# A change to a kernel

A Trainium2 kernel in raw Bass. Each change is traced through the code before it is run; then its result is given, and at the end why.

## The inputs

From the reference program:

~~~python
kernel_name = 'mk_gnn_ffn_d2_gnn_r32_2df3e9'
~~~

The reference program's inputs, by name, type and shape:

~~~text
x: float32 [3125, 256]
src: int32 [53125]
dst: int32 [53125]
edge_weight1: float32 [53125, 1]
L0_gnn_Wq: float32 [256, 256]
L0_gnn_Wk: float32 [256, 256]
L0_gnn_Wv: float32 [256, 256]
L0_gnn_Wp: float32 [256, 256]
L0_gnn_bp: float32 [256]
L0_gnn_ln1_g: float32 [256]
L0_gnn_ln1_b: float32 [256]
L0_gnn_ln2_g: float32 [256]
L0_gnn_ln2_b: float32 [256]
L0_gnn_W1: float32 [256, 1024]
L0_gnn_b1: float32 [1024]
L0_gnn_W2: float32 [1024, 256]
L0_gnn_b2: float32 [256]
L0_ffn_router_w: float32 [8, 256]
L0_ffn_w1: float32 [8, 256, 256]
L0_ffn_b1: float32 [8, 256]
L0_ffn_w2: float32 [8, 256, 256]
L0_ffn_b2: float32 [8, 256]
L1_gnn_W0: float32 [256, 256]
L1_gnn_b0: float32 [256]
L1_gnn_g0: float32 [256]
L1_gnn_beta0: float32 [256]
L1_gnn_W1: float32 [256, 256]
L1_gnn_b1: float32 [256]
L1_gnn_g1: float32 [256]
L1_gnn_beta1: float32 [256]
L1_ffn_Wr: float32 [256, 8]
L1_ffn_br: float32 [8]
L1_ffn_ln_g: float32 [8, 256]
L1_ffn_ln_b: float32 [8, 256]
L1_ffn_W1: float32 [8, 256, 1024]
L1_ffn_b1: float32 [8, 1024]
L1_ffn_W2: float32 [8, 1024, 256]
L1_ffn_b2: float32 [8, 256]
~~~

## The kernel

This version passes the check below. Parts that the changes do not touch are left out, as marked.

~~~python
import math
import numpy as np
import concourse.bass as bass
from concourse import mybir
from contextlib import ExitStack
F32 = mybir.dt.float32
F16 = mybir.dt.float16
F32R = mybir.dt.float32r
I32 = mybir.dt.int32
U16 = mybir.dt.uint16
ALU = mybir.AluOpType
ACT = mybir.ActivationFunctionType
AX = mybir.AxisListType
ALL_MAX = bass.bass_isa.ReduceOp.max
P = 128
N = 3125
D = 256
KD = D // P
NT = -(-N // P)
E = 53125
ET = -(-E // P)
ETP = ET + 4
# ... lines 23 to 28 stand in the diff
NEXP, TOPK = 8, 2
BT = 256
NBLK = (N * TOPK + NEXP * (BT - 1)) // BT
NSLOT = NBLK * BT
NB = NBLK + 2
# ... lines 34 to 40 stand in the diff
QW = HEADS * (HD + 1)
KVW = QW + D
TCH = 4
WD = 32
NW = NT * P // WD
NQ = P // WD
QS = 832
HS = 2 * QS
CHUNK = 6
WITHIN = "a window's tiles lie within the edges"
# ... lines 51 to 54 left out
NO = NB + AHEAD + 2
UNIT_LO = (0, 4, 7, 10, 13, 16, 19, 22, NT)
UNITS = len(UNIT_LO) - 1
# ... lines 58 to 77 left out
F_GRPW = F_GRP + GK
# ... lines 79 to 99 left out
def edge_constants():
# ... lines 101 to 104 left out
    c[:, F_GRPW:F_GRPW + GK * NT] = np.tile(np.arange(NT), GK)
    c[:, F_KBASE:F_KBASE + NW] = P * np.arange(NW)
    return c
class Chain:
    def __init__(self, eng, sem):
        self.eng, self.sem, self.n = eng, sem, 0
    def __call__(self, ins):
        ins.then_inc(self.sem, 1)
        self.n += 1
        self.eng.wait_ge(self.sem, self.n)
def over_tiles(eng, step, count=NT):
# ... lines 116 to 141 left out
def wait_if(eng, sem, value):
    if not isinstance(value, int) or value > 0:
        eng.wait_ge(sem, value)
# ... lines 145 to 154 left out
        def _(pool):
            for lo, hi in runs:
                pool.sem_clear(range(lo, hi))
# ... lines 158 to 169 left out
        step = s.enter_context(nc.semaphore("ln_step" + tag))
        var_ready = s.enter_context(nc.semaphore("ln_var_ready" + tag))
        std_ready = s.enter_context(nc.semaphore("ln_std_ready" + tag))
        block = s.enter_context(nc.Block())
# ... lines 174 to 189 left out
        def _(act):
            act.wait_ge(var_ready, 1)
            act.activation(std, var, ACT.Sqrt, bias=k["EPSC"][:, 0:1]).then_inc(std_ready, 1)
def front(k):
# ... lines 194 to 196 left out
    HR = 4
    ident, ones = C[:, C_IDENT:C_IDENT + P], C[:, C_ONES:C_ONES + P]
    with ExitStack() as s:
        def sb(name, shape, dt=F32):
            return s.enter_context(nc.sbuf_tensor(name, shape, dt))
        def sem(name):
            return s.enter_context(nc.semaphore(name))
# ... lines 204 to 211 left out
        ge, both = sb("win_ge", [NW, ETP]), sb("win_both", [NW, ETP])
        last1, firstr = sb("last_plus1", [NW, 1]), sb("first_rev", [NW, 1])
        span, cnt = sb("win_span", [NT, 1]), sb("win_cnt", [NT, 1])
        spani, cnti = sb("win_span_i", [NT, 1], I32), sb("win_cnt_i", [NT, 1], I32)
        both2 = sb("win_rhs", [NT, 2, NT])
        ws = sb("win_start_cnt", [P, 2, NT])
        zero = sb("win_zero", [P, NT])
        cinc, base = sb("win_cinc", [P, NT]), sb("win_base", [P, NT])
# ... lines 220 to 225 stand in the diff
        hs = [sb(f"h_row{b}", [P, D]) for b in range(HR)]
        hT = [sb(f"hT{b}", [P, KD, P]) for b in range(2)]
        kv = [sb(f"kv_out{b}", [P, KVW]) for b in range(HR)]
# ... lines 229 to 231 left out
        count, countf, nought, smod, key = k["COUNT"], k["COUNTF"], k["NOUGHT"], k["SMOD"], k["KEY"]
# ... lines 233 to 243 left out
        table_ready, table_out, table_in = sem("table_ready"), sem("table_out"), sem("table_in")
        dst_in, nar_ready, nar_placed = sem("dst_in"), sem("nar_ready"), sem("nar_placed")
        step, zeroed = sem("group_step"), sem("zeroed")
# ... lines 247 to 251 left out
        block = s.enter_context(nc.Block())
        kv_rows = a["kv"].rearrange("(t p) d -> t p d", p=P)
        @block.sync
        def _(sp):
# ... lines 256 to 265 left out
            sp.dma_start(count[:], a["counting"]).then_inc(count_in, 16)
            def store(n):
                sp.wait_ge(kv_ready, n + 1)
                sp.dma_start(kv_rows[n], kv[n % HR][:]).then_inc(kv_stored[n % HR], 16)
            for n in range(12):
                store(n)
            sp.wait_ge(table_ready, 1)
            sp.dma_start(a["groups"].rearrange("(p g) -> p g", p=P),
# ... lines 274 to 284 stand in the diff
        def _(pool):
# ... lines 286 to 288 left out
            for b in range(HR):
                pool.memset(heads(kv[b][:, 0:QW])[:, :, HD:HD + 1], 1.0).then_inc(units_set, 1)
# ... lines 291 to 305 left out
        def _(dve):
# ... lines 307 to 380 left out
            dve.tensor_scalar(nrows[:, 0, :], ident[0:NW, 0:NW], nfirst[:, 0:1], None, ALU.mult).then_inc(nar_ready, 1)
            dve.tensor_scalar(nrows[:, 1, :], ident[0:NW, 0:NW], ncnt[:, 0:1], None, ALU.mult).then_inc(nar_ready, 1)
# ... lines 383 to 437 left out
            link(dve.tensor_tensor(big[:], k["CF"][:, F_GRPW:F_GRPW + GK * NT].rearrange("p (g w) -> p g w", w=NT),
                                   wv[:].unsqueeze(2).to_broadcast(wide), ALU.is_equal))
# ... lines 440 to 442 left out
            link(dve.tensor_reduce(tv[:], big[:], AX.X, ALU.add))
            link(dve.scalar_tensor_tensor(out=tv[:], in0=grp, scalar=float(GT), in1=tv[:],
                                          op0=ALU.mult, op1=ALU.add))
# ... lines 446 to 451 stand in the diff
            link(dve.tensor_scalar(k["GTURNS"][:], pairi[:], GTURN.bit_length() - 1, None, ALU.arith_shift_right))
# ... lines 453 to 457 left out
            for b in range(2):
                link(dve.tensor_tensor_scan(ninc[:, b, :], ntab[:, 1, b:NW:2], nzero[:, 0:NW // 2], 0.0, ALU.add,
# ... lines 460 to 572 left out
def table_values(nc, engine, table, lo, most):
    why = "the chip computed the table within these bounds"
    values = nc.values_load_multi_w_load_instructions(
        table[0:1, at(lo, len(most))], engines=[engine], min_val=0, max_val=max(most),
        skip_runtime_bounds_check_because=why)[1]
    return [nc.s_assert_within(v, 0, m, skip_runtime_bounds_check_because=why) for v, m in zip(values, most)]
def adjacency(k):
    nc, a, C = k["nc"], k["a"], k["C"]
    ENG = mybir.EngineType
    TURN = 4
    with ExitStack() as s:
        def sb(name, shape, dt=F32):
            return s.enter_context(nc.sbuf_tensor("adj_" + name, shape, dt))
        def sem(name):
            return s.enter_context(nc.semaphore("adj_" + name))
        count, countf, nought, smod, key = k["COUNT"], k["COUNTF"], k["NOUGHT"], k["SMOD"], k["KEY"]
# ... lines 589 to 592 left out
        step, summed, far_ready = sem("step"), sem("summed"), [sem(f"far_ready{b}") for b in range(2)]
# ... lines 594 to 604 left out
        block = s.enter_context(nc.Block())
# ... lines 606 to 609 left out
        def chunks_of(eng, kind, w):
            packed, = table_values(nc, kind, k["WTAB"], 2 * w, [GPACK * (ETP + 1) - 1])
# ... lines 612 to 616 left out
        def _(sp):
            for part in fills:
                sp.dma_start(part, k["R"][:, 0:part.shape[1], :]).then_inc(zeros_out, 16)
            def window(w, b, i):
                sp.wait_ge(evicted, w + 3)
                sp.dma_start(a["adj"][at(w)].rearrange("o q d s -> (o q d) s"), out[b][:]).then_inc(stored[b], 16)
            over_windows(sp, window)
            for b in range(TURN):
                sp.wait_ge(stored[b], 16 * (NW // TURN) + 16)
            sp.wait_ge(zeros_out, 16 * len(fills))
# ... lines 627 to 658 left out
            link(dve.tensor_scalar(k["MAXRUNS"][:], runs, k["FLAG"][0:1, 0:1], 1.0, ALU.mult, ALU.add))
        @block.gpsimd
        def _(pool):
            pool.partition_all_reduce(mostall[:], k["MOST"][:], P, ALL_MAX).then_inc(all_ready, 1)
            pool.memset(k["ACC"][:], 0.0)
            wide = [P, NT + 1, P]
            pool.tensor_tensor(k["WHERE"][:], C[:, C_IOTA:C_IOTA + P].unsqueeze(1).to_broadcast(wide),
                               C[:, C_WBASE:C_WBASE + NT + 1].unsqueeze(2).to_broadcast(wide), ALU.add)
# ... lines 667 to 690 left out
        def _(act):
# ... lines 692 to 694 left out
            def last_onehot(w, b):
                p = b % 2
                f, m, v0 = chunks_of(act, ENG.Activation, w)
                with act.Fori(0, m) as j:
                    t = nc.s_assert_within(f + CHUNK * j + CHUNK - 1, 0, ETP + CHUNK - 1,
                                           skip_runtime_bounds_check_because=WITHIN)
# ... lines 701 to 706 left out
            def evict(w, b, turn):
                act.wait_ge(stored[b], 16 * turn + 16)
                act.wait_ge(summed, w + 1)
                act.copy(out[b][:].rearrange("p (c s) -> p c s", c=2), pA[b % 2][:, :, 0:QS // 2]).then_inc(evicted, 1)
# ... lines 711 to 717 left out
            for w in range(NW - TURN, NW):
                if w + 1 < NW:
                    last_onehot(w + 1, (w + 1) % TURN)
                evict(w, w % TURN, w // TURN)
def normalise(eng, k, out, rows, n):
    return eng.tensor_scalar(out, rows, column(k["RSTD"], n), column(k["NMR"], n), ALU.mult, ALU.add)
def heads(ap):
# ... lines 725 to 730 stand in the diff
def attention_edges(k):
    nc, a, C, QX, ACC = k["nc"], k["a"], k["C"], k["QX"], k["ACC"]
    ident, where = C[:, C_IDENT:C_IDENT + P], k["WHERE"]
    ENG = mybir.EngineType
    RING = GTURN
    with ExitStack() as s:
        def sb(name, shape, dt=F32):
            return s.enter_context(nc.sbuf_tensor(name, shape, dt))
        def sem(name):
            return s.enter_context(nc.semaphore(name))
        kv = [sb(f"kv_pair{r}", [P, GT, KVW]) for r in range(RING)]
# ... lines 742 to 748 left out
        wv = [spare[:, GT * (P * RING + VWC * v):GT * (P * RING + VWC * (v + 1))].rearrange("p (j c) -> p j c", c=VWC)
# ... lines 750 to 758 left out
        sums_ready, acc_done, dist_ready = sem("pair_sums_ready"), sem("acc_done"), sem("dist_ready")
# ... lines 760 to 775 stand in the diff
                sp.dma_start(idx[r][:], a["src"][:, at(t, GT)]).then_inc(idx_in[r], 16)
# ... lines 777 to 783 stand in the diff
                for j in range(GT):
                    pool.indirect_dma_start(kv[r][:, j, :], None, a["kv"], bass.IndirectOffsetOnAxis(
                        ap=idx[r][:, j:j + 1], axis=0)).then_inc(kv_in[r], 16)
            over_pairs_of_tiles(pool, step)
        @block.vector
        def _(dve):
            def weigh(u, r):
                dve.wait_ge(exp_ready, u + 1)
                dve.tensor_tensor(wv[r % 4][:, :, 0:D].rearrange("p j (h c) -> p j h c", c=HD),
# ... lines 793 to 805 stand in the diff
                wait_if(dve, red_ready, u)
                dve.tensor_tensor(prod[:], kv[r][:, :, 0:QW], pQ[q][:, :, 0:QW], ALU.mult).then_inc(prod_ready, 1)
                if not (first and r == 0):
                    weigh(u - 1, (r - 1) % RING)
                dve.wait_ge(prod_ready, u + 1)
                wait_if(dve, exp_ready, u - 1)
# ... lines 812 to 831 stand in the diff
                                         bias=column(k["DST"], t + j))
                ins.then_inc(dist_ready, 1)
                act.wait_ge(dist_ready, u + 1)
                wait_if(act, sums_ready, u - 5)
                act.activation(oh[r][:], dist[q][:], ACT.Relu, bias=C[:, C_ONES:C_ONES + 1],
                               scale=-1.0).then_inc(oh_ready, 1)
            def copy_turned(u, q):
# ... lines 839 to 847 stand in the diff
                for j in range(GT):
# ... lines 849 to 862 stand in the diff
            def turn(u, r, q):
                pe.wait_ge(oh_ready, u + 1)
                wait_if(pe, oht_ready, u - 1)
# ... lines 866 to 873 stand in the diff
                    mm = pe.matmul(pQ[q][:, j, 0:QW], oht[q][:, j, :], QX[:, at(w), :].squeeze(1), start=True,
                                   stop=True)
                mm.then_inc(q_ready, 1)
            def sum_up(u, r, q, weighed):
                pe.wait_ge(wv_ready, weighed)
                pe.wait_ge(acc_done, u + 3)
# ... lines 880 to 897 stand in the diff
def attention_max(k):
# ... lines 899 to 901 left out
    with ExitStack() as s:
        def sb(name, shape, dt=F32):
            return s.enter_context(nc.sbuf_tensor("amax_" + name, shape, dt))
        def sem(name):
            return s.enter_context(nc.semaphore("amax_" + name))
        idx, kv = sb("idx", [P, 1], I32), sb("kv", [P, KVW])
# ... lines 908 to 914 left out
        idx_ready, tally, kv_in = sem("idx_ready"), sem("tally"), k["amax_kv_in"]
# ... lines 916 to 932 stand in the diff
                pool.wait_ge(idx_ready, v + 1)
                pool.sem_inc(tally, 1)
                pool.indirect_dma_start(kv[:], None, a["kv"], bass.IndirectOffsetOnAxis(
                    ap=idx[:, 0:1], axis=0)).then_inc(kv_in, 16)
            over_edge_tiles(pool, tile)
        @block.vector
        def _(dve):
            STEPS = 7
            def tile(v, g, j):
# ... lines 942 to 948 stand in the diff
                then(dve.tensor_scalar(pen[:], oh[:], -1.0, FAR, ALU.add, ALU.mult), 2)
# ... lines 950 to 953 left out
                then(dve.tensor_tensor(prod[:], kv[:, 0:QW], pQ[:, 0:QW], ALU.mult), 3)
# ... lines 955 to 972 left out
                              ALU.mult)
# ... lines 974 to 980 stand in the diff
                pe.matmul(pQ[:, 0:QW], oht[:], QX[:, at(w), :].squeeze(1), start=True, stop=True).then_inc(q_ready, 1)
                pe.wait_ge(cand_ready, v + 1)
                for h in range(HEADS):
                    mm = pe.transpose(pC[h // 4][:, h % 4, :], cand[:, h, :], ident)
                mm.then_inc(cand_turned, 1)
            over_edge_tiles(pe, tile)
# ... lines 987 to 990 left out
        def sb(name, shape, dt=F32):
            return s.enter_context(nc.sbuf_tensor(name, shape, dt))
        def sem(name):
            return s.enter_context(nc.semaphore(name))
# ... lines 995 to 1004 left out
        block = s.enter_context(nc.Block())
        @block.sync
        def _(sp):
            sp.dma_start(w[:], a["w_p"]).then_inc(w_in, 16)
            sp.dma_start(bp[:], a["rows0"][:, 0, :]).then_inc(w_in, 16)
# ... lines 1010 to 1020 left out
            def step(n, b, i, first, last):
                if not last:
                    divide(n + 2, b)
                dve.wait_ge(mm_done, n + 1)
                dve.scalar_tensor_tensor(out=part[b][:].unsqueeze(1), in0=X[:, at(n), :], scalar=column(k["RSTD"], n),
                                         in1=pO[b][:, 0:D].unsqueeze(1), op0=ALU.mult,
                                         op1=ALU.add).then_inc(part_ready, 1)
                if not first or b:
                    spread_of(n - 1)
                dve.wait_ge(part_ready, n + 1)
                dve.scalar_tensor_tensor(out=R[:, at(n), :], in0=part[b][:].unsqueeze(1), scalar=column(k["NMR"], n),
                                         in1=bp[:].unsqueeze(1), op0=ALU.add, op1=ALU.add).then_inc(r_ready, 1)
# ... lines 1033 to 1041 left out
        def _(pool):
            pool.tensor_copy(k["EDGES_IN"][:], ACC[:, 0:NT, VW])
        @block.scalar
        def _(act):
            def step(n, b, i, first, last):
                act.wait_ge(turned, n + 1)
                wait_if(act, mm_done, n - 1)
                act.copy(oT[b][:], pT[b][:, 0:KD, :]).then_inc(oT_ready, 1)
            over_tiles(act, step)
# ... lines 1051 to 1058 left out
            def step(n, b, i, first, last):
                if not last:
                    turn(n + 1, 1 - b)
                pe.wait_ge(oT_ready, n + 1)
                wait_if(pe, part_ready, n - 1)
                for c in range(KD):
                    mm = pe.matmul(pO[b][:, 0:D], oT[b][:, c, :], w[:, c, :], start=(c == 0), stop=(c == KD - 1))
                mm.then_inc(mm_done, 1)
# ... lines 1067 to 1069 left out
def ffn_blocks(k, ln2):
# ... lines 1071 to 1073 left out
    HC, BR = hidden // P, BT // P
# ... lines 1075 to 1081 left out
    EARLY = BR * HALF
    with ExitStack() as s:
        def sb(what, shape, dt=F32):
            return s.enter_context(nc.sbuf_tensor("ffn" + what, shape, dt))
        def sem(what):
            return s.enter_context(nc.semaphore("ffn" + what))
# ... lines 1088 to 1105 left out
        block = s.enter_context(nc.Block())
        @block.sync
        def _(sp):
            sp.dma_start(gb[:], a["rows0"][:, 1:3, :]).then_inc(gb_in, 16)
            sp.dma_start(pack[:], a["ffn"][0]).then_inc(pack_in, 16)
            sp.dma_start(ln2[:], a["rows0"][:, 3:5, :]).then_inc(ln2_in, 16)
        @block.gpsimd
        def _(pool):
            pool.wait_ge(ln2_in, 16)
            for lo in range(0, NT, 5):
                pool.tensor_tensor(X[:, lo:lo + 5, :], X[:, lo:lo + 5, :], ln2[:, 1:2, :].to_broadcast([P, 5, D]),
                                   ALU.add).then_inc(ln2_added, 1)
# ... lines 1118 to 1204 left out
            def step(j, b, i, first, last):
                if not first:
                    act.wait_ge(y_done, j - 1)
                for h in range(HC):
                    act.wait_ge(hidden_done, HC * j + h + 1)
                    act.activation(hid[b][:, h, :], pH[h % NH][:, 0:BT], ACT.Gelu,
                                   bias=pack[:, B1 + h:B1 + h + 1]).then_inc(gelu_done, 1)
# ... lines 1212 to 1261 left out
        def sem(name):
            return stack.enter_context(nc.semaphore(tag + name))
# ... lines 1264 to 1312 left out
        def sb(name, shape, dt=F32):
            return stack.enter_context(nc.sbuf_tensor("heavy_" + name, shape, dt))
# ... lines 1315 to 1319 left out
        self.step, self.flagged, self.counted, self.picked, self.summed = (
            stack.enter_context(nc.semaphore("heavy_" + what)) for what in
            ("step", "flagged", "counted", "picked", "summed"))
    def vector(self, dve):
        k, C = self.k, self.k["C"]
        link = Chain(dve, self.step)
# ... lines 1326 to 1373 left out
        block = s.enter_context(nc.Block())
        @block.sync
        def _(sp):
            logits.sync(sp)
        @block.tensor
        def _(pe):
            heavy.tensor(pe)
            logits.tensor(pe, x_ready)
        @block.scalar
        def _(act):
            for c, part in chunks_:
                for n in range(part.start, part.stop):
                    ins = act.activation(R[:, n, :], R[:, n, :], ACT.Identity, bias=k["NMR"][:, n:n + 1],
                                         scale=k["RSTD"][:, n:n + 1])
                ins.then_inc(normed, 1)
                logits.scalar(act, slice(4 * c, 4 * c + 4))
            for _, part in chunks_:
                logits.scalar(act, part)
            logits.finish(act)
        @block.vector
        def _(dve):
            heavy.vector(dve)
            link = Chain(dve, step_done)
            for c, part in chunks_:
                dve.wait_ge(normed, c + 1)
                link(dve.tensor_tensor(R[:, part, :], R[:, part, :],
                                       ln2[:, 0:1, :].to_broadcast([P, part.stop - part.start, D]), ALU.mult))
                dve.tensor_tensor(X[:, part, :], X[:, part, :], R[:, part, :], ALU.add).then_inc(x_ready, 1)
                dve.wait_ge(x_ready, c + 1)
                for n in range(part.start, part.stop):
                    dve.bn_stats(ST[:, n, :], X[:, n, :])
    finish_ln(k, "3")
def moe_route(k, layer):
# ... lines 1407 to 1410 left out
    with ExitStack() as s:
        def sb(name, shape, dt=F32):
            return s.enter_context(nc.sbuf_tensor(tag + name, shape, dt))
        def sem(name):
            return s.enter_context(nc.semaphore(tag + name))
# ... lines 1416 to 1418 left out
        m1, m2, rank, wsum = (sb(n, [P, NT]) for n in ("first", "second", "rank", "wsum"))
        member, cum, slot = sb("member", bytok), k["RUN"], sb("slot", byexp)
        before = sb("before", bytok)
        ends, adj, binc, cnt = k["ENDS"], k["ADJ"], k["BINC"], sb("cnt", [P, NEXP])
        blki, blk, nought = sb("blk_i", [P, NEXP], I32), sb("blk", [P, NEXP]), sb("zero", [P, NEXP])
        where = sb("where", [P, NT, TOPK])
        pairs = sb("pairs", [1, 1], I32)
# ... lines 1426 to 1430 left out
        block = s.enter_context(nc.Block())
        @block.sync
        def _(sp):
            if layer == 1:
                sp.dma_start(rbias[:], a["rbias1"]).then_inc(w_in, 16)
# ... lines 1436 to 1503 left out
        def _(act):
            act.wait_ge(diff_ready, 1)
            act.activation(prob[:], lg[:], ACT.Exp).then_inc(exp_ready, 1)
        @block.tensor
        def _(pe):
            pe.wait_ge(cnt_ready, 1)
            members = member[:].rearrange("p e t -> p (e t)")
            pe.matmul(pPre[:, 0:NEXP * NT], tri, members, start=True, stop=True)
            pe.matmul(pTot[:, 0:NEXP * NT], ones, members, start=True, stop=True).then_inc(sums_ready, 1)
# ... lines 1513 to 1516 left out
        std_ready, step = s.enter_context(nc.semaphore("std2_ready")), s.enter_context(nc.semaphore("ln2_step"))
        block = s.enter_context(nc.Block())
        @block.scalar
        def _(act):
            act.activation(std[:], k["RSTD2"][:], ACT.Sqrt, bias=k["EPSC"][:, 0:1]).then_inc(std_ready, 1)
        @block.vector
        def _(dve):
            link = Chain(dve, step)
            dve.wait_ge(std_ready, 1)
            link(dve.reciprocal(std[:], std[:]))
            link(dve.tensor_tensor(k["RSTD2"][:], k["RSTD"][:], std[:], ALU.mult))
            link(dve.tensor_tensor(k["NMR2"][:], k["NMR"][:], std[:], ALU.mult))
# ... lines 1529 to 1532 left out
        def sb(name, shape, dt=F32):
            return stack.enter_context(nc.sbuf_tensor(tag + name, shape, dt))
        self.limit, self.cut = sb("limit", [P, 1]), sb("cut", [P, 2, NEXP])
        self.edge, self.seen, self.count = sb("edge", [P, 2]), sb("seen", [P, 2, NEXP * NT]), sb("count", [P, 2])
        self.under, self.expert, self.past = sb("under", [P, NEXP - 1]), sb("expert", [P, 1]), sb("past", [P, 1])
        self.tiles, self.group_i, self.group = sb("tiles", [P, 2]), sb("group_i", [P, 1], I32), sb("group", [P, 1])
        self.key, self.diag, self.less = sb("key", [P, 1]), sb("key_diag", [P, P]), sb("less", [P, NB])
        self.pos, self.hit, self.word = sb("pos", [P, 1]), sb("pos_onehot", [P, NB]), sb("word", [P, 1])
        self.first, self.by = sb("first_tile", [1, NB]), sb("needed_by", [1, NGRP, NB])
        self.need, self.need_i = sb("need", [1, NGRP]), sb("need_i", [1, NGRP], I32)
        self.step, self.diag_ready, self.keys_ready, self.hit_ready, self.rows_done, self.ready = (
            stack.enter_context(nc.semaphore(tag + what)) for what in
            ("step", "diag_ready", "keys_ready", "hit_ready", "rows_done", "ready"))
    def vector(self, dve):
        k, C = self.k, self.k["C"]
        link = Chain(dve, self.step)
# ... lines 1549 to 1553 left out
        link(dve.scalar_tensor_tensor(out=self.cut[:, 1, :], in0=self.cut[:, 0, :], scalar=-float(BT), in1=ends,
                                      op0=ALU.add, op1=ALU.min))
# ... lines 1556 to 1563 left out
        link(dve.scalar_tensor_tensor(out=self.tiles[:], in0=self.expert[:, 0:1].to_broadcast([P, 2]), scalar=-float(NT),
                                      in1=self.count[:], op0=ALU.mult, op1=ALU.add))
        link(dve.tensor_scalar(self.tiles[:], self.tiles[:], 0.0, float(NT - 1), ALU.max, ALU.min))
        link(dve.tensor_scalar(self.key[:], self.tiles[:, 0:1], float(P), pid, ALU.mult, ALU.add))
        link(dve.scalar_tensor_tensor(out=self.key[:], in0=self.past[:], scalar=float(64 * P), in1=self.key[:],
                                      op0=ALU.mult, op1=ALU.add))
        dve.tensor_scalar(self.diag[:], ident, self.key[:, 0:1], None, ALU.mult).then_inc(self.diag_ready, 1)
        link(dve.scalar_tensor_tensor(out=self.tiles[:, 1:2], in0=self.past[:], scalar=float(P), in1=self.tiles[:, 1:2],
                                      op0=ALU.mult, op1=ALU.add))
# ... lines 1573 to 1576 left out
        link(dve.scalar_tensor_tensor(out=self.word[:], in0=self.expert[:], scalar=64.0, in1=pid, op0=ALU.mult,
                                      op1=ALU.add))
# ... lines 1579 to 1608 left out
def experts(k, layer):
# ... lines 1610 to 1612 left out
    HC, BR = hidden // P, BT // P
# ... lines 1614 to 1618 left out
    RING = 8
    with ExitStack() as s:
        def sb(what, shape, dt=F32):
            return s.enter_context(nc.sbuf_tensor(tag + what, shape, dt))
        def sem(what):
            return s.enter_context(nc.semaphore(tag + what))
# ... lines 1625 to 1635 left out
        sums, warm = [sb(f"sum{b}", [P, D]) for b in range(RING)], sb("warm", [P, 1])
# ... lines 1637 to 1654 left out
        block = s.enter_context(nc.Block())
        slots_in = a["slots_in"].rearrange("(j r p) d -> j p r d", p=P, r=BR)
        slots_out = a["slots_out"].rearrange("(j r p) d -> j p r d", p=P, r=BR)
# ... lines 1658 to 1662 left out
        def _(sp):
            def load_rows(j, b, used):
                slot, e = block_of(nc, mybir.EngineType.SP, k, j)
                group = sp.value_load(k["WHEN"][0:1, at(j)], min_val=1, max_val=NGRP)
                wait_if(sp, turned, used)
                sp.sem_inc(tally, 1)
                sp.wait_ge(landed, group)
                sp.sem_inc(tally, 1)
                sp.dma_start(rows[b][:], slots_in[at(slot)].squeeze(0)).then_inc(rows_in[b], 16)
# ... lines 1672 to 1674 left out
            def store(j, b, ready):
# ... lines 1676 to 1678 left out
                sp.dma_start(slots_out[at(slot)].squeeze(0), y[b][:]).then_inc(y_out[b], 16)
# ... lines 1680 to 1718 left out
            for landed_, count in [(y_out[0], n + 1), (y_out[1], n), (rows_in[0], n + 1), (rows_in[1], n + 1),
                                   (rest_in[0], n + 1), (rest_in[1], n + 1 if layer else n)]:
                sp.wait_ge(landed_, 16 * count)
# ... lines 1722 to 1741 left out
        def _(pool):
# ... lines 1743 to 1755 left out
            for g in range(NGRP):
                pairs = pool.value_load(k["NEED"][0:1, g:g + 1], min_val=1, max_val=NBLK // 2)
# ... lines 1758 to 1766 left out
        def _(dve):
# ... lines 1768 to 1778 left out
            def step(j, b, i, first, last):
                half[0] = i + b
                copy_turned(j + 1, 1 - b)
                dve.wait_ge(y_done, j + 1)
                dve.wait_ge(rest_in[b], 16 * (i + 1))
                wait_if(dve, y_out[b], 16 * i if not first else 0)
                for r in range(BR):
                    ins = dve.tensor_tensor(y[b][:, r, :], pY[b][r][:, 0:D], rest[b][:, B2 - G:], ALU.add)
                ins.then_inc(y_ready, 1)
# ... lines 1788 to 1793 left out
            def add_second(n):
                dve.wait_ge(first_done, n + 1)
                dve.scalar_tensor_tensor(out=X[:, n, :], in0=back[:, n, 1, :], scalar=k["W12"][:, n, 1:2],
                                         in1=sums[n % RING][:], op0=ALU.mult, op1=ALU.add).then_inc(x_ready, 1)
# ... lines 1798 to 1808 left out
            dve.tensor_scalar(k["CSLOT"][:], k["SLOT"][:], float(NSLOT), None, ALU.is_lt).then_inc(slots_ready, 1)
# ... lines 1810 to 1830 left out
        def _(act):
# ... lines 1832 to 1847 left out
            def store(j, b, ready):
                slot, _ = block_of(nc, mybir.EngineType.Activation, k, j)
                act.wait_ge(y_ready, ready)
                act.dma_start(slots_out[at(slot)].squeeze(0), y[b][:]).then_inc(y_out[b], 16)
# ... lines 1852 to 1911 left out
def graph_and_experts(k):
# ... lines 1913 to 1915 left out
    EARLY = HS // P
    COUNT, FIRST = (EARLY, NT - EARLY), (0, EARLY)
# ... lines 1918 to 1926 left out
    RING, SUMS = 4, 8
    HC, BR = FFN // P, BT // P
# ... lines 1929 to 1934 left out
    with ExitStack() as s:
        def sb(name, shape, dt=F32):
            return s.enter_context(nc.sbuf_tensor("ge_" + name, shape, dt))
        def sem(name):
            return s.enter_context(nc.semaphore("ge_" + name))
        def sems(name, count):
            return [sem(f"{name}{i}") for i in range(count)]
# ... lines 1942 to 1971 left out
        sums = [R[:, EARLY + b, :] for b in range(SUMS)]
# ... lines 1973 to 1985 left out
        member, cum, before = ([carve(NEXP, COUNT[ph]) for ph in range(2)] for _ in range(3))
# ... lines 1987 to 1989 left out
        binc, start, adj = ([carve(NEXP) for _ in range(2)] for _ in range(3))
# ... lines 1991 to 1994 left out
        table, chosen = carve(3, NEXP), carve(3)
        limit, end, begin, last, first, key, past, full, early, pos, shift, word, unit = (carve(1) for _ in range(13))
# ... lines 1997 to 1999 left out
        need_i, pairs = carve(NGRP).bitcast(I32), carve(1).bitcast(I32)
# ... lines 2001 to 2013 left out
        deg_done, r_ready, step, spread = sem("deg_done"), sem("r_ready"), sem("step"), sem("spread")
# ... lines 2015 to 2034 left out
        block = s.enter_context(nc.Block())
        slots_in = a["slots_in"].rearrange("(j r p) d -> j p r d", p=P, r=BR)
        slots_out = a["slots_out"].rearrange("(j r p) d -> j p r d", p=P, r=BR)
# ... lines 2038 to 2046 left out
        def later_blocks(eng, step_of):
            eng.wait_ge(order_ready, 2)
# ... lines 2049 to 2054 left out
        def _(sp):
# ... lines 2056 to 2071 left out
            def load_rows(j, b, used):
                place, e = block_of(nc, mybir.EngineType.SP, k, j)
                group = sp.value_load(k["WHEN"][0:1, at(j)], min_val=1, max_val=UNITS)
                wait_if(sp, t_done, used)
                sp.sem_inc(tally, 1)
                sp.wait_ge(landed, group)
                sp.sem_inc(tally, 1)
                sp.dma_start(rows[b], slots_in[at(place)].squeeze(0)).then_inc(rows_in[b], 16)
# ... lines 2080 to 2084 left out
            def store(j, b, ready):
# ... lines 2086 to 2088 left out
                sp.dma_start(slots_out[at(place)].squeeze(0), out[b]).then_inc(y_out[b], 16)
# ... lines 2090 to 2114 left out
            for landed_, count in [(y_out[0], n + 1), (y_out[1], n), (rows_in[0], n + 1), (rows_in[1], n + 1),
                                   (rest_in[0], n + 1), (rest_in[1], n + 1)]:
                sp.wait_ge(landed_, 16 * count)
# ... lines 2118 to 2239 left out
        def _(pool):
# ... lines 2241 to 2264 left out
            for g in range(NGRP):
                turns = pool.value_load(k["NEED"][0:1, g:g + 1], min_val=1, max_val=NO // 2 - 1)
# ... lines 2267 to 2275 left out
        def _(dve):
# ... lines 2277 to 2711 left out
            def add_second(n):
                dve.wait_ge(first_done, n + 1)
                dve.scalar_tensor_tensor(out=X[:, n, :], in0=back[1][:, n, :], scalar=k["W12"][:, n, 1:2],
                                         in1=sums[n % SUMS], op0=ALU.mult, op1=ALU.add).then_inc(x_ready, 1)
# ... lines 2716 to 2721 left out
        def _(pe):
# ... lines 2723 to 2908 left out
            def step_of(j, b, i):
                hidden(j, b, i)
                turn_rows(j + 1, 1 - b, i + b)
# ... lines 2912 to 2918 stand in the diff
def spread(row):
# ... lines 2920 to 2953 left out
def program(nc, a):
    with ExitStack() as life:
        k = {"nc": nc, "a": a}
        def keep(name, shape, dt=F32, until=life):
            k[name] = until.enter_context(nc.sbuf_tensor(name + "_kept", shape, dt))
# ... lines 2959 to 2968 left out
        with ExitStack() as gnn:
            keep("R", [P, NT + 1, D], F32, gnn)
            keep("INVDEG", [P, NT], F32, gnn)
            keep("EDGES_IN", [P, NT], F32, gnn)
            keep("HEAVY_ROWS", [1, HEAVY], I32, gnn)
            with ExitStack() as att:
                keep("CF", [P, F_END], F32, att)
                keep("DST", [P, ETP], F32, att)
                keep("SRC", [P, ETP], I32, att)
# ... lines 2978 to 2984 stand in the diff
                keep("QX", [P, NT + 1, QW], F32, att)
                keep("COUNT", [P, QS], F16, att)
                keep("COUNTF", [P, QS], F32, att)
                keep("NOUGHT", [P, P], F16, att)
                keep("SMOD", [P, ETP + CHUNK], F32, att)
                keep("KEY", [P, ETP + CHUNK], F32, att)
                front(k)
# ... lines 2992 to 2997 stand in the diff
            recycle_semaphores(nc)
# ... lines 2999 to 3015 left out
~~~

## The check

Each version is built for the chip and then run in the instruction-level simulator with its race detector on. The run must end, and the outputs must be finite and agree with the reference within bounds. A version can fail by a data race, a semaphore race, a deadlock, NaN or inf, wrong values, a read of memory that it has not written, or a refusal by the build. The simulator fills memory that was never written with NaN and refuses most reads of bytes that still belong to an earlier tile.

## Change 1, to the kernel above

~~~diff
--- before.py
+++ after.py
@@ -23,6 +23,8 @@
 GT = 2
 GTURN = 8
 GPACK = 512
+GBITS = 14
+WBITS = 5
 HEADS, HD = 8, 32
 FFN = 1024
 EPS = 1e-5
@@ -34,7 +36,7 @@
 GN = 4
 NGRP = -(-NT // GN)
 PAD_DST = NT * P
-GK = -(-(NT * -(-ET // GT) + 2 * GTURN) // P)
+GK = 4 * -(-(NT * -(-ET // GT) + 2 * GTURN) // (4 * P))
 NG = GK * P
 VW = D + HEADS
 VWC = VW + 1
@@ -220,6 +222,7 @@
         big = sb("grp_big", [P, GK, NT])
         wv, tv = sb("grp_w", [P, GK]), sb("grp_t", [P, GK])
         table = sb("grp_table", [P, GK], I32)
+        pairs, windows = sb("grp_pairs", [P, GK // 2], I32), sb("grp_windows", [P, GK // 4], I32)
         pairf, pairi = sb("pair_f", [1, 1]), sb("pair_i", [1, 1], I32)
         w = sb("qkv_w", [P, KD, 3 * D])
         ln = sb("ln_tmp0", [P, 5, NT + 1])
@@ -274,11 +277,12 @@
                          table[:]).then_inc(table_out, 16)
             for n in range(12, 16):
                 store(n)
-            sp.wait_ge(table_out, 16)
-            sp.dma_start(k["GROUPS"][0:1, :], a["groups"].rearrange("(o g) -> o g", o=1)).then_inc(table_in, 16)
+            sp.wait_ge(table_ready, 3)
+            sp.dma_start(a["pairs"].rearrange("(p g) -> p g", p=P), pairs[:]).then_inc(table_out, 16)
+            sp.dma_start(a["windows"].rearrange("(p g) -> p g", p=P), windows[:]).then_inc(table_out, 16)
+            sp.wait_ge(table_out, 48)
             for n in range(16, NT):
                 store(n)
-            sp.wait_ge(table_in, 16)
             for b in range(HR):
                 sp.wait_ge(kv_stored[b], 16 * len(range(b, NT, HR)))
         @block.gpsimd
@@ -446,6 +450,15 @@
             link(dve.tensor_scalar(tv[:], tv[:], float(ET), None, ALU.min))
             dve.scalar_tensor_tensor(out=table[:], in0=wv[:], scalar=float(GPACK), in1=tv[:], op0=ALU.mult,
                                      op1=ALU.add).then_inc(table_ready, 1)
+            dve.wait_ge(table_ready, 1)
+            link(dve.scalar_tensor_tensor(out=tv[:, 0:GK // 4], in0=wv[:, 3:GK:4], scalar=float(1 << WBITS),
+                                          in1=wv[:, 2:GK:4], op0=ALU.mult, op1=ALU.add))
+            link(dve.scalar_tensor_tensor(out=tv[:, 0:GK // 4], in0=tv[:, 0:GK // 4], scalar=float(1 << WBITS),
+                                          in1=wv[:, 1:GK:4], op0=ALU.mult, op1=ALU.add))
+            dve.scalar_tensor_tensor(out=windows[:], in0=tv[:, 0:GK // 4], scalar=float(1 << WBITS),
+                                     in1=wv[:, 0:GK:4], op0=ALU.mult, op1=ALU.add).then_inc(table_ready, 1)
+            link(dve.tensor_scalar(pairs[:], table[:, 1:GK:2], GBITS, None, ALU.logical_shift_left))
+            dve.tensor_tensor(pairs[:], pairs[:], table[:, 0:GK:2], ALU.bitwise_or).then_inc(table_ready, 1)
             begin(14)
             lengths(8)
             link(dve.tensor_scalar(pairi[:], cinc[0:1, NT - 1:NT], float(GTURN - 1), None, ALU.add))
@@ -725,6 +738,8 @@
     return ap.rearrange("p (h c) -> p h c", c=HD + 1)
 def group_of(nc, engine, table, u):
     packed, = table_values(nc, engine, table, u, [GPACK * (NT + 1) - 1])
+    return unpacked(nc, packed)
+def unpacked(nc, packed):
     why = "the chip computed the table within these bounds"
     return (nc.s_assert_within(packed & (GPACK - 1), 0, ET, skip_runtime_bounds_check_because=why),
             nc.s_assert_within(packed >> (GPACK.bit_length() - 1), 0, NT, skip_runtime_bounds_check_because=why))
@@ -760,16 +775,29 @@
         block = s.enter_context(nc.Block())
         def over_pairs_of_tiles(eng, step):
             turns = eng.value_load(k["GTURNS"][0:1, 0:1], min_val=2, max_val=NG // GTURN - 1)
+            words = []
             for r in range(RING):
-                step(r, r, 0, True)
+                step(r, r, 0, True, words)
             with eng.Fori(1, turns) as i:
+                words = []
                 for r in range(RING):
-                    step(RING * i + r, r, i, False)
+                    step(RING * i + r, r, i, False, words)
             return turns
+        def pairs_of_groups(engine, first, count):
+            values = table_values(nc, engine, k["GPAIRS"], first, [(1 << (2 * GBITS)) - 1] * count)
+            return [unpacked(nc, nc.s_assert_within((v >> (GBITS * q)) & ((1 << GBITS) - 1), 0, GPACK * (NT + 1) - 1,
+                                                    skip_runtime_bounds_check_because=WITHIN))
+                    for v in values for q in range(2)]
+        def windows_of_groups(engine, first, count):
+            values = table_values(nc, engine, k["GWINDOWS"], first, [(1 << (4 * WBITS)) - 1] * count)
+            return [nc.s_assert_within((v >> (WBITS * q)) & ((1 << WBITS) - 1), 0, NT,
+                                       skip_runtime_bounds_check_because=WITHIN) for v in values for q in range(4)]
         @block.sync
         def _(sp):
-            def step(u, r, i, first):
-                t, _ = group_of(nc, ENG.SP, k["GROUPS"], u)
+            def step(u, r, i, first, words):
+                if r == 0:
+                    words.extend(pairs_of_groups(ENG.SP, RING // 2 * i, RING // 2))
+                t, _ = words[r]
                 if not first:
                     sp.wait_ge(kv_in[r], 16 * GT * i)
                     sp.sem_inc(tally, 1)
@@ -777,7 +805,7 @@
             n = over_pairs_of_tiles(sp, step)
         @block.gpsimd
         def _(pool):
-            def step(u, r, i, first):
+            def step(u, r, i, first, words):
                 wait_if(pool, wv_ready, u + 1 - RING)
                 pool.wait_ge(idx_in[r], 16 * (i + 1))
                 pool.sem_inc(tally, 1)
@@ -793,13 +821,12 @@
                                   kv[r][:, :, QW:KVW].rearrange("p j (h c) -> p j h c", c=HD),
                                   wv[r % 4][:, :, D:VW].unsqueeze(3).to_broadcast([P, GT, HEADS, HD]),
                                   ALU.mult).then_inc(wv_ready, 1)
-            def accumulate(u, q, sums, before):
-                _, w = group_of(nc, ENG.DVE, k["GROUPS"], u)
+            def accumulate(w, q, sums, before):
                 dve.wait_ge(sums_ready, sums)
                 dve.wait_ge(acc_done, before)
                 dve.tensor_tensor(ACC[:, at(w), :], ACC[:, at(w), :], pA[q][:, 0:VWC].unsqueeze(1),
                                   ALU.add).then_inc(acc_done, 1)
-            def step(u, r, i, first):
+            def step(u, r, i, first, words):
                 q = r % 2
                 dve.wait_ge(kv_in[r], 16 * GT * (i + 1))
                 dve.wait_ge(q_ready, u + 1)
@@ -812,20 +839,25 @@
                 dve.tensor_reduce(red[q][:].rearrange("p j h -> p (j h)"),
                                   prod[:].rearrange("p j (h c) -> p (j h) c", c=HD + 1), AX.X,
                                   ALU.add).then_inc(red_ready, 1)
+                if first and r == 3:
+                    words.extend(windows_of_groups(ENG.DVE, 0, 2))
+                if not first and r == 0:
+                    words.extend(windows_of_groups(ENG.DVE, 2 * i - 1, 3))
                 if not (first and r < 3):
-                    accumulate(u - 3, 1 - q, u, u + 1)
+                    accumulate(words[r - 3 if first else r + 1], 1 - q, u, u + 1)
             for v in range(4):
                 dve.memset(wv[v][:, :, VW:VWC], 1.0)
             dve.sem_inc(acc_done, 4)
             n = over_pairs_of_tiles(dve, step)
             weigh(RING * n - 1, RING - 1)
-            accumulate(RING * n - 3, 1, RING * n, RING * n + 1)
-            accumulate(RING * n - 2, 0, RING * n + 1, RING * n + 2)
-            accumulate(RING * n - 1, 1, RING * n + 2, RING * n + 3)
+            words = windows_of_groups(ENG.DVE, 2 * n - 1, 1)
+            accumulate(words[1], 1, RING * n, RING * n + 1)
+            accumulate(words[2], 0, RING * n + 1, RING * n + 2)
+            accumulate(words[3], 1, RING * n + 2, RING * n + 3)
         @block.scalar
         def _(act):
-            def onehots(u, r, q):
-                t, w = group_of(nc, ENG.Activation, k["GROUPS"], u)
+            def onehots(group, u, r, q):
+                t, w = group
                 wait_if(act, oh_ready, u - 1)
                 for j in range(GT):
                     ins = act.activation(dist[q][:, j, :], where[:, at(w), :].squeeze(1), ACT.Square, scale=-1.0,
@@ -839,9 +871,11 @@
                 act.wait_ge(turned, u + 1)
                 wait_if(act, q_ready, u - 1)
                 act.copy(oht[q][:], pT[q][:, 0:GT, :]).then_inc(oht_ready, 1)
-            def step(u, r, i, first):
+            def step(u, r, i, first, words):
                 q = r % 2
-                t, _ = group_of(nc, ENG.Activation, k["GROUPS"], u)
+                if r == 0:
+                    words.extend(pairs_of_groups(ENG.Activation, RING // 2 * i, RING // 2 + 2))
+                t, _ = words[r]
                 copy_turned(u + 2, q)
                 act.wait_ge(red_ready, u + 1)
                 wait_if(act, sums_ready, u - 1)
@@ -849,14 +883,15 @@
                     ins = act.activation(wv[r % 4][:, j, D:VW], red[q][:, j, :], ACT.Exp, scale=1.0 / math.sqrt(HD),
                                          bias=column(k["BIAS"], t + j))
                 ins.then_inc(exp_ready, 1)
-                onehots(u + 4, (r + 4) % RING, q)
+                onehots(words[r + 4], u + 4, (r + 4) % RING, q)
             act.activation(red[0][:, 0, 0:1], k["EPSC"][:], ACT.Exp)
-            onehots(0, 0, 0)
-            onehots(1, 1, 1)
+            opening = pairs_of_groups(ENG.Activation, 0, 2)
+            onehots(opening[0], 0, 0, 0)
+            onehots(opening[1], 1, 1, 1)
             copy_turned(0, 0)
             copy_turned(1, 1)
-            onehots(2, 2, 0)
-            onehots(3, 3, 1)
+            onehots(opening[2], 2, 2, 0)
+            onehots(opening[3], 3, 3, 1)
             over_pairs_of_tiles(act, step)
         @block.tensor
         def _(pe):
@@ -866,8 +901,7 @@
                 for j in range(GT):
                     mm = pe.transpose(pT[q][:, j, :], oh[r][:, j, :], ident)
                 mm.then_inc(turned, 1)
-            def spread_q(u, q):
-                _, w = group_of(nc, ENG.PE, k["GROUPS"], u)
+            def spread_q(w, u, q):
                 pe.wait_ge(oht_ready, u + 1)
                 wait_if(pe, prod_ready, u - 1)
                 for j in range(GT):
@@ -880,18 +914,21 @@
                 for j in range(GT):
                     mm = pe.matmul(pA[q][:, 0:VWC], oh[r][:, j, :], wv[r % 4][:, j, :], start=(j == 0), stop=(j == GT - 1))
                 mm.then_inc(sums_ready, 1)
-            def step(u, r, i, first):
+            def step(u, r, i, first, words):
                 q = r % 2
-                spread_q(u + 2, q)
+                if r == 0:
+                    words.extend(windows_of_groups(ENG.PE, 2 * i, 3))
+                spread_q(words[r + 2], u + 2, q)
                 turn(u + 3, (r + 3) % RING, 1 - q)
                 if not (first and r < 2):
                     sum_up(u - 2, (r - 2) % RING, q, u - 1)
             pe.sem_inc(sums_ready, 2)
             turn(0, 0, 0)
             turn(1, 1, 1)
-            spread_q(0, 0)
+            opening = windows_of_groups(ENG.PE, 0, 1)
+            spread_q(opening[0], 0, 0)
             turn(2, 2, 0)
-            spread_q(1, 1)
+            spread_q(opening[1], 1, 1)
             n = over_pairs_of_tiles(pe, step)
             sum_up(RING * n - 2, RING - 2, 0, RING * n)
             sum_up(RING * n - 1, RING - 1, 1, RING * n)
@@ -916,17 +953,27 @@
         oh_ready, turned, oht_ready, q_ready = sem("oh_ready"), sem("turned"), sem("oht_ready"), sem("q_ready")
         cand_ready, cand_turned, tile_done, step = (sem("cand_ready"), sem("cand_turned"), sem("tile_done"),
                                                     sem("step"))
+        words_in, groups_in = sem("words_in"), sem("groups_in")
+        groups = sb("groups", [1, NG], I32)
         block = s.enter_context(nc.Block())
         def over_edge_tiles(eng, step_of):
-            groups = eng.value_load(k["MAXRUNS"][0:1, 0:1], min_val=1, max_val=NG)
+            eng.wait_ge(groups_in, 16)
+            turns = eng.value_load(k["MAXRUNS"][0:1, 0:1], min_val=1, max_val=NG)
             tiles = eng.value_load(k["MAXRUNS"][0:1, 1:2], min_val=1, max_val=GT)
-            with eng.Fori(0, groups) as g:
+            with eng.Fori(0, turns) as g:
                 with eng.Fori(0, tiles) as j:
                     step_of(GT * g + j, g, j)
+        @block.sync
+        def _(sp):
+            sp.dma_start(groups[:], a["groups"].rearrange("(o g) -> o g", o=1)).then_inc(groups_in, 16)
+            sp.dma_start(k["GPAIRS"][:], a["pairs"].rearrange("(o g) -> o g", o=1)).then_inc(words_in, 16)
+            sp.dma_start(k["GWINDOWS"][:], a["windows"].rearrange("(o g) -> o g", o=1)).then_inc(words_in, 16)
+            sp.wait_ge(words_in, 32)
+            sp.wait_ge(groups_in, 16)
         @block.gpsimd
         def _(pool):
             def tile(v, g, j):
-                t, _ = group_of(nc, mybir.EngineType.Pool, k["GROUPS"], g)
+                t, _ = group_of(nc, mybir.EngineType.Pool, groups, g)
                 pool.wait_ge(tile_done, v + 1)
                 pool.sem_inc(tally, 1)
                 pool.tensor_copy(idx[:], k["SRC"][:, at(t + j)]).then_inc(idx_ready, 1)
@@ -942,7 +989,7 @@
                 def then(ins, n):
                     ins.then_inc(step, 1)
                     dve.wait_ge(step, STEPS * v + n)
-                t, w = group_of(nc, mybir.EngineType.DVE, k["GROUPS"], g)
+                t, w = group_of(nc, mybir.EngineType.DVE, groups, g)
                 then(dve.tensor_scalar(oh[:], iota, column(C, C_WBASE + w), column(k["DST"], t + j), ALU.add,
                                        ALU.is_equal), 1)
                 dve.sem_inc(oh_ready, 1)
@@ -974,7 +1021,7 @@
         @block.tensor
         def _(pe):
             def tile(v, g, j):
-                _, w = group_of(nc, mybir.EngineType.PE, k["GROUPS"], g)
+                _, w = group_of(nc, mybir.EngineType.PE, groups, g)
                 pe.wait_ge(oh_ready, v + 1)
                 pe.transpose(pT[:, 0:P], oh[:], ident).then_inc(turned, 1)
                 pe.wait_ge(oht_ready, v + 1)
@@ -2912,7 +2959,7 @@
                 for h in range(HC):
                     results(j, b, h)
             later_blocks(pe, step_of)
-SCRATCH = [("groups", (NG,), I32), ("adj", (NW, NQ, WD, QS), U16), ("kv", (NT * P, KVW), F32), ("slots_in", (NSLOT + 3 * BT, D), F32), ("slots_out", (NSLOT + 3 * BT, D), F32)]
+SCRATCH = [("groups", (NG,), I32), ("pairs", (NG // 2,), I32), ("windows", (NG // 4,), I32), ("adj", (NW, NQ, WD, QS), U16), ("kv", (NT * P, KVW), F32), ("slots_in", (NSLOT + 3 * BT, D), F32), ("slots_out", (NSLOT + 3 * BT, D), F32)]
 def chunks(w):
     r, c = w.shape
     return np.ascontiguousarray(w.reshape(r // P, P, c).transpose(1, 0, 2))
@@ -2978,7 +3025,6 @@
                 keep("BIAS", [P, ETP], F32, att)
                 keep("FLAG", [P, 1], F32, att)
                 keep("MAXRUNS", [1, 2], I32, att)
-                keep("GROUPS", [1, NG], I32, att)
                 keep("GTURNS", [1, 1], I32, att)
                 keep("WTAB", [1, 2 * (NW + 2)], I32, att)
                 keep("MOST", [P, 4], F32, att)
@@ -2992,6 +3038,8 @@
                 keep("ACC", [P, NT + 1, VWC], F32, att)
                 keep("WHERE", [P, NT + 1, P], F32, att)
                 adjacency(k)
+                keep("GPAIRS", [1, NG // 2], I32, att)
+                keep("GWINDOWS", [1, NG // 4], I32, att)
                 attention_max(k)
                 attention_edges(k)
                 attention_out(k)
~~~

### Trace

1. The hunks in order.
 - Constants: GBITS 14 and WBITS 5 are added, and GK is rounded to a multiple of 4.
 - `front` buffers: `pairs` [P, GK//2] and `windows` [P, GK//4], both I32.
 - `front` sync: the GROUPS load goes; two stores to DRAM `pairs` and `windows` arrive; the waits are `table_ready` 3 and `table_out` 48.
 - `front` vector: five instructions pack the words, and `table_ready` rises to 3.
 - `group_of` is split, giving `unpacked`.
 - `attention_edges`: every engine reads packed words from GPAIRS or GWINDOWS, eight groups a turn.
 - `attention_max`: a local `groups` [1, NG], semaphores `words_in` and `groups_in`, and a new sync body that loads three tables.
 - SCRATCH gains two DRAM arrays. GROUPS is no longer kept; GPAIRS and GWINDOWS are kept after `adjacency`.

2. Sizes. N = 3125 gives NT = 25. E = 53125 gives ET = 416. The count 25·208 + 16 is 5216, so GK goes from 41 to 4·11 = 44 and NG is 5632. A group is at most 25·512 + 416 = 13216, below 2^14 = 16384. Two make 28 bits, positive in int32. A window is at most 25, below 32; four make 20 bits.

3. Is the window packing exact, given fp32 arithmetic on VectorE? The Trainium skill's VectorE page says integers are exact only below 2^24. The largest result is below 2^20, and each Horner step is smaller, so it is exact. The pairs do exceed 2^24, but they use `ALU.logical_shift_left` and `ALU.bitwise_or` on I32 operands. The skill's page on DVE scalar operands says raw-bit mode keeps these exact on the 32-bit lane. The value 13216·2^14 therefore survives.

4. Element order. The flat store is `"(p g) -> p g"`, so group u sits at p = u // 44, g = u % 44. With 44 divisible by 4, flat pair word k holds groups 2k (low, from `0:GK:2`) and 2k+1 (high). Window word k holds 4k to 4k+3, with `wv[:, 0:GK:4]` added last and therefore lowest. The readers shift by `GBITS * q` and `WBITS * q`, lowest first, which matches.

5. Hazards in the packing. `tv` is read by the table instruction and then overwritten; `dve.wait_ge(table_ready, 1)` stands between, and only that instruction can have raised it. Both `tv` steps go through `link`, so the windows instruction reads finished data. `pairs` is shifted under `link` before the OR. `table` is read by the shift while its store also reads it; both are reads. Could `table_ready` reach 3 without the windows word? There are exactly three increments, so 3 needs all three instructions complete.

6. Sync in `front`. Is there a cycle, with sync waiting for 3 before storing tiles 16 onward? Sync already waited for 1 before tile 12, and the vector engine goes from 1 to 3 waiting only on `table_ready` 1 and its own chain. Nothing there depends on a later store. `sp.wait_ge(table_out, 48)` is the sum of all three DMAs, so the shared semaphore is unambiguous and DRAM has landed. The removed `table_in` wait belonged to the removed load.

7. `attention_max` loads. `groups_in` has one DMA; `over_edge_tiles` begins with `eng.wait_ge(groups_in, 16)` for each engine that calls it, before `group_of(nc, ..., groups, g)`. `words_in` takes two DMAs and is awaited at 32. Who orders GPAIRS before `attention_edges` reads it? `sp.wait_ge(words_in, 32)` stands before the end of the sync body, and the next phase opens a separate `nc.Block()`. The same boundary separates the loads from bytes released by `adjacency`. All 2816 and 1408 words are written, since the DRAM arrays were filled from full tiles.

8. Indices in `attention_edges`, with i running 1 to turns−1 and turns ≤ 5632/8 − 1 = 703.
 - SP: words 4i to 4i+3 cover groups 8i to 8i+7; `words[r]` is group u.
 - ACT: six words, twelve groups; `words[r + 4]` peaks at 11. At i = 702 the end is 2808 + 6 = 2814, inside 2816. The opening's two words give groups 0 to 3.
 - PE: three words from 2i give 8i to 8i+11; `words[r + 2]` peaks at 9. The last end is 1407, inside 1408. The opening word supplies groups 0 and 1.

9. DVE lags by three. On the first turn at r = 3, words 0 and 1 give groups 0 to 7; `words[r - 3]` is 0 for u = 3 and 4 for u = 7. At i = 1, r = 0, words 1 to 3 give groups 4 to 15; `words[1]` is group 5 = 8−3. At r = 7, `words[8]` is 12 = 15−3. In the tail, word 2n−1 starts at 8n−4, and indices 1, 2, 3 are 8n−3, 8n−2, 8n−1. Could 2i−1 be negative? The loop starts at 1. The list is renewed both before the loop and inside its body, so no stale value crosses.

10. Have any waits in the edge pipeline gone? `onehots`, `spread_q` and `accumulate` keep their `wait_ge` lines; only the source of t and w changed. The pool step only gains an unused argument.

11. Space. `front` loses a 20992-byte GROUPS and gains hundreds of bytes. During `attention_edges` the two tables take 11264 + 5632 = 16896, less than before. `attention_max` holds 22528 + 16896 = 39424, about 18 KB more, but lacks the 8·2·520·4 = 33280 bytes of `kv_pair` that `attention_edges` holds. Its visible buffers are a few KB, plus 4 KB for a [P, 8, P] `cand`. The total cannot be formed, since lines 908 to 914 are left out, yet the peak seems to remain in another phase. Two further semaphores are added.

12. Left-out lines could reuse the names `pairs` or `windows` in `front`; no printed line does. Leftover uses of `k["GROUPS"]` are not visible either.

13. Weighing: no fault was found. The riskiest new access is the lagged DVE read at `2 * i - 1`, closed by `words[r - 3 if first else r + 1]`, with the cross-phase load closed by `sp.wait_ge(words_in, 32)`. The forecast is a pass; the residual risk is a build refusal over registers or space.

Verdict before the run: it passes the check (chance of passing: 85 in 100).

### Result

The version passed the check. It also gave the right result on a Trainium2 chip.

## Why change 1 passed

A near version failed with a data race:

~~~text
RaceCondition: Single-core race (core 0)
WRITE(grp_t) without proper synchronization with prior op READ(grp_t) which is DVE instruction #123, but this WRITE is only synchronized with DVE instructions through #122.
Prior Instruction I-480 : DVE TensorScalarPtr wait:S[group_step]>=88 out=[dt.int32@grp_table_set:[[44, 128], [1, 44]]] in=[dt.float32@grp_w_set:[[44, 128], [1, 44]], 512, dt.float32@grp_t_set:[[44, 128], [1, 44]]] op0=AluOpType.mult reverse0=False op1=AluOpType.add reverse1=False apply_transpose=False is_tensor_scalar_addr=False is_scalar_tensor_tensor=True is_tensor_tensor_scan=False negate_second_output=False  update:S[table_ready]++1
[cut]
~~~

From that version to this one:

~~~diff
--- before.py
+++ after.py
@@ -451,4 +451,5 @@
             dve.scalar_tensor_tensor(out=table[:], in0=wv[:], scalar=float(GPACK), in1=tv[:], op0=ALU.mult,
                                      op1=ALU.add).then_inc(table_ready, 1)
+            dve.wait_ge(table_ready, 1)
             link(dve.scalar_tensor_tensor(out=tv[:, 0:GK // 4], in0=wv[:, 3:GK:4], scalar=float(1 << WBITS),
                                           in1=wv[:, 2:GK:4], op0=ALU.mult, op1=ALU.add))
@@ -457,5 +458,4 @@
             dve.scalar_tensor_tensor(out=windows[:], in0=tv[:, 0:GK // 4], scalar=float(1 << WBITS),
                                      in1=wv[:, 0:GK:4], op0=ALU.mult, op1=ALU.add).then_inc(table_ready, 1)
-            dve.wait_ge(table_ready, 1)
             link(dve.tensor_scalar(pairs[:], table[:, 1:GK:2], GBITS, None, ALU.logical_shift_left))
             dve.tensor_tensor(pairs[:], pairs[:], table[:, 0:GK:2], ALU.bitwise_or).then_inc(table_ready, 1)
~~~

The easiest place to break is the reuse of `tv` in `front`. The instruction that writes `table[:]` reads `tv[:]`, and the next packing instruction writes `tv[:, 0:GK // 4]` on the same engine.

`Chain` does not cover that pair. `link` waits on `group_step` only after its own instruction, and the table instruction increments `table_ready`, not `group_step`. The added `dve.wait_ge(table_ready, 1)` directly after it closes the gap: no earlier increment of `table_ready` is printed, so 1 means that the read of `tv` is finished.

The near version had that same wait after the `windows` instruction. Its message reports a WRITE of `grp_t` not synchronized with I-480, DVE instruction #123, whose output is `grp_table` and whose update is `table_ready`. The write is ordered only through #122. The writing instruction is cut off; likely it is the first `link(...)` on `tv`.

The deciding rule comes from the message: program order on DVE does not order a write after an earlier read, so a wait or an explicit drain must. The Trainium skill's VectorE page measures only stale reads after writes between neighbouring DVE instructions. The near version on a chip: not run.

Moving the wait loses nothing for `pairs`: the shift's read of `table` still follows it.

The trace in hindsight. The forecast was right. Step 5 decided it: it found `tv` read and then overwritten, and closed that with `dve.wait_ge(table_ready, 1)`, the line that the near version had too late.

Step 1 is false in "every engine reads packed words": Pool reads neither GPAIRS nor GWINDOWS, and its `step` uses `idx`, as step 10 half admits. The recounts of 13216, 5632, 2814, 1407, 39424 and the DVE offsets hold.

Step 11 could not total the space, and step 12 could not see leftover `k["GROUPS"]` uses or reused names, because lines are left out. The simulator pass settles that the build accepts this version and that those doubts cause no failure there; the right result on the chip is a separate observation.

To carry over. When a scratch buffer is reused on VectorE right after an instruction that reads it, check that a wait that covers that reader (such as one on the semaphore which it increments) or an explicit drain stands before the overwrite; a chain that has only waited for earlier instructions does not cover it.
